# A change to a kernel

A Trainium2 kernel in raw Bass. Each change is traced through the code before it is run; then its result is given, and at the end why.

## The inputs

From the reference program:

~~~python
kernel_name = 'mk_flamingo_gated_d2_seqx_r8_46c3a9'
~~~

The reference program's inputs, by name, type and shape:

~~~text
x: float32 [16, 128, 256]
ctx_2048: float32 [16, 128, 256]
mask_Bx1x2048_fk1: float32 [16, 1, 256]
g_xattn: float32 [2]
g_ffn: float32 [2]
L0_xattn_Wq: float32 [128, 128]
L0_xattn_bq: float32 [128]
L0_xattn_Wk: float32 [128, 128]
L0_xattn_bk: float32 [128]
L0_xattn_Wv: float32 [128, 128]
L0_xattn_bv: float32 [128]
L0_ffn_gate_w: float32 [1024, 256]
L0_ffn_gate_b: float32 [1024]
L0_ffn_val_w: float32 [1024, 256]
L0_ffn_val_b: float32 [1024]
L0_ffn_out_w: float32 [256, 1024]
L0_ffn_out_b: float32 [256]
L1_xattn_q_w: float32 [256, 2048]
L1_xattn_q_b: float32 [2048]
L1_xattn_k_w: float32 [256, 2048]
L1_xattn_k_b: float32 [2048]
L1_xattn_v_w: float32 [256, 2048]
L1_xattn_v_b: float32 [2048]
L1_xattn_ki_w: float32 [256, 2048]
L1_xattn_ki_b: float32 [2048]
L1_xattn_vi_w: float32 [256, 2048]
L1_xattn_vi_b: float32 [2048]
L1_xattn_o_w: float32 [2048, 256]
L1_xattn_o_b: float32 [256]
L1_xattn_nq_s: float32 [2048]
L1_xattn_nkt_s: float32 [2048]
L1_xattn_nki_s: float32 [2048]
L1_ffn_positions: int32 [2, 128]
L1_ffn_ln1_w: float32 [256]
L1_ffn_ln2_w: float32 [256]
L1_ffn_q_w: float32 [3072, 256]
L1_ffn_kv_w: float32 [4160, 256]
L1_ffn_o_w: float32 [256, 2048]
L1_ffn_gate_w: float32 [16, 256]
L1_ffn_w1: float32 [16, 352, 256]
L1_ffn_w2: float32 [16, 256, 176]
L1_ffn_sh_gu_w: float32 [704, 256]
L1_ffn_sh_down_w: float32 [256, 352]
~~~

## The kernel

This version passes the check below. Parts that the changes do not touch are left out, as marked.

~~~python
import numpy as np
from contextlib import ExitStack
import concourse.bass as bass
from concourse import mybir
from concourse.bass import ds
F32 = mybir.dt.float32
F32R = mybir.dt.float32r
BF16 = mybir.dt.bfloat16
ALU = mybir.AluOpType
ACT = mybir.ActivationFunctionType
AX = mybir.AxisListType
P = 128
BATCHES, TOKENS, DIM = 16, 128, 256
KT = DIM // P
# ... lines 15 to 21 left out
class Scope:
    def __init__(self, nc, stack, tag):
        self.nc, self.stack, self.tag, self.sems = nc, stack, tag, []
        stack.callback(self.release)
# ... lines 26 to 29 left out
    def sb(self, name, shape, dt=F32):
        return self.stack.enter_context(self.nc.sbuf_tensor(f"{self.tag}_{name}", shape, dt))
    def ps(self, name, shape, dt=F32):
        return self.stack.enter_context(self.nc.psum_tensor(f"{self.tag}_{name}", shape, dt))
    def sem(self, name):
        self.sems.append(self.nc.alloc_semaphore(f"{self.tag}_{name}"))
        return self.sems[-1]
def after(eng, sem, value):
    if not (isinstance(value, int) and value <= 0):
        eng.wait_ge(sem, value)
# ... lines 40 to 51 left out
    x = stack.enter_context(nc.sbuf_tensor("x_sb", [P, BATCHES, DIM], F32))
    ident = stack.enter_context(nc.sbuf_tensor("ident", [P, P], F32))
# ... lines 54 to 67 left out
    def __init__(self, nc, stack, wkT, wqT, ctxT):
        s = Scope(nc, stack, "hold")
        self.weights = s.sb("wk", [P, HEADS, GW]), s.sb("wq", [P, HEADS, GW])
        self.parts = s.sb("gram", [P, 8 * GW])
        self.bb = s.sb("bb", [P, 2])
        self.ld_w = s.sem("ld_wk"), s.sem("ld_wq")
        self.ld_ct = s.sem("ld_ct")
        self.sources, self.ctxT = (wkT, wqT), ctxT
# ... lines 76 to 86 left out
    def low(self, n, k):
        c = GW * (4 + 2 * n + k)
        return self.parts[:, c:c + GW].bitcast(F32R)
def attend_channels(nc, res, io, gate, work):
    x_sb, ident = res["x"], res["ident"]
    with ExitStack() as stack:
# ... lines 93 to 111 left out
        half = s.sb("half", [P, BATCHES])
# ... lines 113 to 129 left out
        early = prob[0:4, :, :, :].rearrange("p a t n -> p (a t n)")
# ... lines 131 to 141 left out
        ld_x, ld_c, ld_m = ([s.sem(f"{n}{k}") for k in range(2)] for n in ("ld_x", "ld_c", "ld_m"))
        w_hi, w_lo, b_hi, b_ext = s.sem("w_hi"), s.sem("w_lo"), s.sem("b_hi"), s.sem("b_ext")
# ... lines 144 to 164 left out
        FIRST = 4
# ... lines 166 to 631 left out
def bit_linear_ffn(nc, res, gate_w, val_w, out_w, bias, bias_part, out_b, gate, blank_rows, work):
    x_sb, ident = res["x"], res["ident"]
    HID = 4 * DIM
    HT = HID // P
    HALF = HID // 2
    FIRST = 4
# ... lines 638 to 640 left out
        raw = s.sb("raw", [P, 3, KT * HID])
# ... lines 642 to 664 left out
        half = s.sb("half", [P, BATCHES])
# ... lines 666 to 695 left out
        ld_b, ld_s = s.sem("ld_b"), s.sem("ld_s")
        consts_ready, tanh_ready, obt_ready, warm_done = (s.sem(n) for n in ("consts", "tanh", "obt_r", "warm_d"))
# ... lines 698 to 713 left out
        PARTS = ((0, FIRST), (FIRST, BATCHES))
# ... lines 715 to 1121 left out
GB = 4
GROUPS = BATCHES // GB
QUADS = HEADS // 4
GT = GB * TOKENS
# ... lines 1126 to 1128 left out
def prepare_text_free(nc, work, x_sb, ident, xn, ctx_sb, own_T, image_T, rqs, nrqs, ob, g, loads, fetch):
    with ExitStack() as stack:
        s = Scope(nc, stack, "r")
        FIRST = 4
        SPAN = 4 * TOKENS
        raw, rkb = work.turned_context(), work.key_rows()
# ... lines 1135 to 1139 left out
        half = s.sb("half", [P, BATCHES])
# ... lines 1141 to 1150 left out
        ld_c, ld_b = loads
        consts, own = s.sem("consts"), s.sem("own")
# ... lines 1153 to 1375 left out
EXPERTS, EXPERT_HID, SHARED_HID, TOPK = 16, 176, 352, 4
QHD = 192
HALF_HID = EXPERT_HID // 2
W_COLS = KT * 2 * EXPERT_HID
# ... lines 1380 to 1414 stand in the diff
        c = W_COLS * (2 * e + n)
        return self.big[:, c:c + W_COLS]
class QuadWeights:
    def __init__(self, nc, stack, tag, w, key_norm):
        s = Scope(nc, stack, tag)
        self.w, self.key_norm = w, key_norm
        self.qk = s.sb("raw_qk", [P, 2, KT, 4 * HD])
        self.vo = s.sb("raw_vo", [P, KT * 4 * HD])
        self.knorm = s.sb("knorm", [P, 2, 4 * HD])
        self.ld_qk, self.ld_v = s.sem("ld_qk"), s.sem("ld_v")
# ... lines 1425 to 1439 left out
def attend_tokens(nc, x_sb, ident, image_T, own_T, first, cols, gate, work, rqs, nrqs, ln1, before, early):
    QC = 4 * HD
    scale = float(QHD) ** -0.5
    with ExitStack() as stack:
# ... lines 1444 to 1453 left out
        spare = work.weights[1][:, :, :].rearrange("p h c -> p (h c)")
# ... lines 1455 to 1475 left out
        half = s.sb("half", [P, GB])
# ... lines 1477 to 1501 left out
        acc_psum, x_added = s.sem("acc_psum"), s.sem("x_added")
        blank, saved = s.sem("blank"), s.sem("saved")
        ln_own, var_ready, rstd_ready, rms_ready = (s.sem(n) for n in ("ln_own", "var_ready", "rstd_ready", "rms_ready"))
# ... lines 1505 to 1511 stand in the diff
        CENTRE = {4 * g_ + 9: g_ for g_ in range(GROUPS)}
        NORMALISE = {4 * g_ + 10: g_ for g_ in range(GROUPS)}
# ... lines 1514 to 1516 left out
        GAUGE = {7: 0, 11: 1, 15: 2}
        ROOT = {8: 0, 12: 1}
# ... lines 1519 to 1525 stand in the diff
            return k if layer == LAYERS - 1 and isinstance(i, int) and i == QUADS - 1 else None
        def quads(eng, body):
            for layer in range(LAYERS):
                body(layer, 0)
                with eng.Fori(1, QUADS - 1) as i:
# ... lines 1531 to 1559 left out
        with nc.Block() as block:
            @block.sync
            def _(sp):
                sp.dma_start(allb[:, :, :], cols).then_inc(ld_b, 16)
                sp.dma_start(g[:, :], gate.broadcast_to([P, 1])).then_inc(ld_b, 16)
                sp.dma_start(wb, ln1.broadcast_to([P, DIM])).then_inc(ld_n, 16)
# ... lines 1566 to 1577 left out
                def save(g_):
                    sp.wait_ge(x_added, ADDED + g_)
                    b = slice(GB * g_, GB * g_ + GB)
                    sp.dma_start(before[b].rearrange("b p n -> p b n"), x_sb[:, b, :]).then_inc(saved, 16)
# ... lines 1582 to 1592 left out
                sp.wait_ge(x_lo, PAIRS)
# ... lines 1594 to 1599 stand in the diff
                    for part in ("qk", "v", "o"):
                        load(1, i, part)
            @block.scalar
            def _(act):
                act.wait_ge(ld_b, 32)
                act.activation(tg[:, :], g[:, :], ACT.Tanh).then_inc(tanh_ready, 1)
                def split_qk(layer, i, h):
# ... lines 1607 to 1613 left out
                    act.activation(wqkv_h[:, 0:2, :, c], raw_qk[:, :, :, c], ACT.Copy).then_inc(wqk_hi, 1)
# ... lines 1615 to 1620 left out
                def split_o(layer, i, h):
# ... lines 1622 to 1627 left out
                    act.activation(wo_h[:, h, :], raw_vo[:, DIM * h:DIM * h + DIM], ACT.Copy).then_inc(wo_hi, 1)
                def copy_k(t, layer, k):
# ... lines 1630 to 1632 left out
                    if layer == 0:
                        ins = act.activation(o, i_, ACT.Identity, bias=bqk[:, 1, k % 4:k % 4 + 1])
                    else:
                        ins = act.activation(o, i_, ACT.Copy)
                    ins.then_inc(k_ready, 1)
                def exponentials(t, layer, k):
                    g_, p = k // 4, k % 2
                    act.wait_ge(nb_ready, t + 1)
                    for b in range(GB):
                        r = GB * g_ + b
                        ins = act.activation(prob[:, p, b, :], prob[:, p, b, :], ACT.Exp, bias=nb[:, p, b:b + 1],
                                             scale=row_scale[layer][:, r:r + 1], accum_out=sums[:, p, b:b + 1])
                    ins.then_inc(exp_ready, 1)
                def copy_pT(t, k):
                    act.wait_ge(pT_psum, t + 1)
                    after(act, oT_psum, t - 1)
                    act.activation(pT[:, k % 2, :, :], pT_ps[:, :, :], ACT.Copy).then_inc(pT_ready, 1)
                def round_oT(t, layer, k):
                    act.wait_ge(oT_psum, t + 1)
                    after(act, acc_psum, t - 1)
                    if layer == 0:
                        ins = act.activation(oT_h[:, k % 2, :, :], oT_ps[:, :, :], ACT.Identity,
                                             bias=bv[:, k % 4:k % 4 + 1])
                    else:
                        ins = act.activation(oT_h[:, k % 2, :, :], oT_ps[:, :, :], ACT.Copy)
                    ins.then_inc(oT_hi, 1)
# ... lines 1659 to 1665 left out
                def high_x(m):
                    act.wait_ge(turned_psum, m + 1)
                    act.activation(pair_of(own_T, m % 8, 0), turned.rearrange("p k b t -> p k (b t)"), ACT.Copy)\
                        .then_inc(x_hi, 1)
                def high_shared(n):
# ... lines 1671 to 1679 stand in the diff
                    for k in range(16):
                        t = (i + QUADS * layer) * 16 + k
                        now = step(layer, i, k)
                        end = final(layer, i, k)
# ... lines 1684 to 1700 left out
                        if now in CENTRE:
# ... lines 1702 to 1707 stand in the diff
                for h in range(4):
# ... lines 1709 to 1716 left out
            def _(pool):
                pool.memset(half[:, :], -0.5).then_inc(blank, 1)
                pool.memset(evens[:, 0, :], scale).then_inc(blank, 1)
                pool.memset(evens[:, 1, :], -scale).then_inc(blank, 1)
# ... lines 1721 to 1724 left out
                def split_v(layer, i):
                    pool.wait_ge(wv_hi, i + QUADS * layer + 1)
                    pool.tensor_tensor(wqkv_l[:, 2, :, :], raw_vo[:, :].rearrange("p (k c) -> p k c", k=KT),
                                       wqkv_h[:, 2, :, :].bitcast(F32), ALU.subtract).then_inc(wv_lo, 1)
                def scalars(g_):
# ... lines 1730 to 1732 left out
                    pool.tensor_tensor(rstd[:, :], var[:, :], half[:, :], ALU.pow).then_inc(rstd_ready, 1)
# ... lines 1734 to 1741 left out
                    pool.tensor_tensor(rms[:, :], shrunk[:, :], half[:, :], ALU.pow).then_inc(rms_ready, 1)
                def root(g_):
                    pool.wait_ge(var_ready, GROUPS + g_ + 1)
                    pool.wait_ge(xn_ready, BATCHES + GB * g_)
                    pool.tensor_tensor(rstd[:, :], var[:, :], half[:, :], ALU.pow).then_inc(rstd_ready, 1)
                def low_shared(n):
                    pool.wait_ge(gu_hi, n + 1)
                    if n == 0:
                        pool.wait_ge(gw_hi, 1)
                        pool.tensor_tensor(early.gw[:, :, 1, :], early.raw_g[:, :, :], early.gw[:, :, 0, :].bitcast(F32),
# ... lines 1752 to 1757 stand in the diff
                    pool.tensor_tensor(early.expert(e, 1), early.raw_w[n][:, :], early.expert(e, 0).bitcast(F32),
                                       ALU.subtract).then_inc(early_lo, 1)
                def body(layer, i):
                    for k in range(16):
                        t = (i + QUADS * layer) * 16 + k
                        now = step(layer, i, k)
                        end = final(layer, i, k)
                        if now in SCALARS:
                            scalars(SCALARS[now])
                        if end in ROOT:
                            root(ROOT[end])
# ... lines 1769 to 1771 left out
                        pool.tensor_tensor(prob[:, k % 2, :, :], prob[:, k % 2, :, :],
                                           rsum[:, k % 2, :].unsqueeze(2).broadcast_to([P, GB, TOKENS]), ALU.mult)\
# ... lines 1774 to 1785 stand in the diff
                    pe.matmul(out, ah, bh, start=start, stop=False)
# ... lines 1787 to 1846 left out
                def body(layer, i):
                    last = following(layer, i) is None
                    q = i + QUADS * layer
                    for k in range(16):
                        t = q * 16 + k
                        now = step(layer, i, k)
                        end = final(layer, i, k)
# ... lines 1854 to 1909 left out
            def _(dve):
# ... lines 1911 to 1917 left out
                def scale_k(i, h):
# ... lines 1919 to 1921 left out
                    for n in range(2):
                        for kt in range(KT):
                            ins = dve.tensor_tensor(raw_qk[:, 1, kt, c], raw_qk[:, 1, kt, c], knorm[:, n, c], ALU.mult)
# ... lines 1925 to 1978 left out
                def rest_oT(t, layer, k):
                    dve.wait_ge(oT_hi, t + 1)
                    o, i_, hi = oT_l[:, k % 2, :, :], oT_ps[:, :, :], oT_h[:, k % 2, :, :].bitcast(F32)
                    if layer == 0:
                        ins = dve.scalar_tensor_tensor(o, i_, bv[:, k % 4:k % 4 + 1], hi, ALU.add, ALU.subtract)
                    else:
                        ins = dve.tensor_tensor(o, i_, hi, ALU.subtract)
# ... lines 1986 to 2039 left out
                def body(layer, i):
                    last = following(layer, i) is None
                    q = i + QUADS * layer
                    for k in range(16):
                        t = q * 16 + k
                        now = step(layer, i, k)
                        end = final(layer, i, k)
# ... lines 2047 to 2097 left out
def token_attentions(nc, res, work, ctx_in, w, cols, key_norm, out_b, gate, ln1, before, early):
    x_sb, ident = res["x"], res["ident"]
    with ExitStack() as stack:
# ... lines 2101 to 2106 left out
        first = QuadWeights(nc, stack, "cw", w, key_norm)
        with ExitStack() as inner:
# ... lines 2109 to 2113 left out
            loads = ld_c, ld_b = i.sem("ld_c"), i.sem("ld_b")
            def fetch(sp):
                sp.dma_start(ctx_sb[:, :, 0:DIM], ctx_in.rearrange("b p n -> p b n")).then_inc(ld_c, 16)
                sp.dma_start(ob[:, :], out_b.broadcast_to([P, DIM])).then_inc(ld_b, 16)
                sp.dma_start(g[:, :], gate.broadcast_to([P, 1])).then_inc(ld_b, 16)
                first.fetch(sp)
            prepare_text_free(nc, work, x_sb, ident, xn, ctx_sb, own_T, image_T, rqs, nrqs, ob, g, loads, fetch)
        attend_tokens(nc, x_sb, ident, image_T, own_T, first, cols, gate, work, rqs, nrqs, ln1, before, early)
PAIRS_ALL = BATCHES * TOKENS * TOPK
SLOT_TILES = PAIRS_ALL // P + EXPERTS - 1
# ... lines 2124 to 2149 stand in the diff
        self.ld_d = s.sem("ld_d")
        self.ld_e = [s.sem(f"ld_e{k}") for k in range(RAW_BUFS)]
# ... lines 2152 to 2157 stand in the diff
            return self.rows[:, n, :]
        n -= X_OWN
# ... lines 2160 to 2162 left out
        return self.raw[:, :, :].rearrange("p b c -> p (b c)")[:, ROW * n:ROW * n + ROW]
    def fetched(self, eng, t):
        eng.wait_ge(self.x_in[t % X_SEMS], 16 * (t // X_SEMS + 1))
# ... lines 2166 to 2170 left out
    def split_hi(self, act, early, n):
        act.wait_ge(self.ld_e[n % RAW_BUFS], 16 * (n // RAW_BUFS + 1))
        act.activation(early.expert(LATER_EXPERTS[n], 0), self.raw[:, n % RAW_BUFS, :], ACT.Copy).then_inc(self.w_hi, 1)
    def split_lo(self, eng, early, n):
        e = LATER_EXPERTS[n]
# ... lines 2176 to 2182 stand in the diff
    UNITS_S = GROUPS * SH_TILES
    LAST = GROUPS - 1
    PAIRS = BATCHES // 2
    TURNS = (4, 5, 6, 7)
# ... lines 2187 to 2206 stand in the diff
        top = s.sb("top", [P, BATCHES, 8])
        rep = s.sb("rep", [P, BATCHES, PAD])
# ... lines 2209 to 2212 left out
        tri = s.sb("tri", [P, P], BF16)
        ones = s.sb("ones", [P, P], BF16)
        count = s.sb("count", [P, EXPERTS])
        stairs = s.sb("stairs", [P, EXPERTS, EXPERTS])
# ... lines 2217 to 2220 left out
        tile_of = s.sb("tile_of", [P, BATCHES, TOPK])
        lane_of = s.sb("lane_of", [P, BATCHES, TOPK])
# ... lines 2223 to 2230 stand in the diff
        due = s.sb("due", [1, PLANES, Y_BUFS])
        g_ps = [s.ps(f"g{k}", [P, GT]) for k in range(2)]
        u_ps = [s.ps(f"u{k}", [P, GT]) for k in range(2)]
# ... lines 2234 to 2236 left out
        turned = {m: a.rearrange("p (k b t) -> p k b t", k=KT, b=2)
                  for m, a in zip(TURNS, (g_ps[1][:, :], u_ps[1][:, :], acc[:, 0:2, :].rearrange("p b c -> p (b c)"),
# ... lines 2239 to 2245 stand in the diff
        l_psum = s.sem("l_psum")
# ... lines 2247 to 2291 stand in the diff
                pool.memset(e[:, :, EXPERTS:PAD], -1.0).then_inc(consts_set, 1)
                pool.memset(ones[:, :], 1.0).then_inc(consts_set, 1)
                pool.wait_ge(half_set, 1)
                pool.wait_ge(var_ready, 1)
                pool.tensor_tensor(rstd[:, :], var[:, :], half[:, :], ALU.pow).then_inc(rstd_ready, 1)
# ... lines 2297 to 2300 left out
                pool.wait_ge(filled, 16)
# ... lines 2302 to 2307 left out
            def _(pe):
# ... lines 2309 to 2341 left out
                def find(b):
# ... lines 2343 to 2348 left out
                    mm.then_inc(found_psum, 1)
# ... lines 2350 to 2363 left out
                        mm.then_inc(done, 1)
                def down(t):
# ... lines 2366 to 2372 stand in the diff
                        after(pe, x_added, g_)
                    for b in range(GB):
                        ah, al = (a[r, p, P * b:P * b + P] for a in (hid_h, hid_l))
                        pe.matmul(acc[:, b, :], ah, d_h[r, j, :], start=(j == 0 and b % 2 == 0), stop=False,
                                  skip_group_check=True)
                        pe.matmul(acc[:, b, :], ah, d_l[r, j, :], start=False, stop=False, skip_group_check=True)
                        mm = pe.matmul(acc[:, b, :], al, d_h[r, j, :], start=False, stop=(j == SH_TILES - 1),
                                       skip_group_check=True)
                    mm.then_inc(acc_psum, 1)
# ... lines 2382 to 2404 left out
            def _(act):
                def high_x(i):
                    m = TURNS[i]
                    act.wait_ge(turned_psum, i + 1)
                    act.activation(pair_of(xT, m, 0), turned[m].rearrange("p k b t -> p k (b t)"), ACT.Copy).then_inc(x_hi, 1)
                def gates(t):
                    r = slice(0, width(t % SH_TILES))
                    act.wait_ge(g_psum, t + 1)
                    after(act, hid_lo, t - 1)
                    act.activation(silu[r, t % 2, :], g_ps[t % 2][r, :], ACT.Silu).then_inc(silu_ready, 1)
                def round_hid(t):
                    r = slice(0, width(t % SH_TILES))
# ... lines 2417 to 2439 stand in the diff
                act.wait_ge(shifted, 1)
                act.activation(e[:, :, 0:EXPERTS], sh[:, :, :], ACT.Exp).then_inc(exp_ready, 1)
# ... lines 2442 to 2457 stand in the diff
                round_hid(UNITS_S - 1)
                for n in range(10, len(LATER_EXPERTS)):
# ... lines 2460 to 2462 left out
            def _(dve):
                links = [0]
                def chained(ins):
                    links[0] += 1
                    ins.then_inc(own, 1)
                    dve.wait_ge(own, links[0])
                def rest_x(i):
                    m = TURNS[i]
                    dve.wait_ge(x_hi, i + 1)
                    dve.tensor_tensor(pair_of(xT, m, 1), turned[m].rearrange("p k b t -> p k (b t)"),
                                      pair_of(xT, m, 0).bitcast(F32), ALU.subtract).then_inc(x_lo, 1)
                def hidden(t):
                    p, r = t % 2, slice(0, width(t % SH_TILES))
                    dve.wait_ge(silu_ready, t + 1)
                    dve.wait_ge(u_psum, t + 1)
                    after(dve, hid_lo, t - 1)
                    dve.tensor_tensor(hid[r, p, :], silu[r, p, :], u_ps[p][r, :], ALU.mult).then_inc(hid_ready, 1)
                def rest_hid(t):
                    p, r = t % 2, slice(0, width(t % SH_TILES))
                    dve.wait_ge(hid_hi, t + 1)
                    dve.tensor_tensor(hid_l[r, p, :], hid[r, p, :], hid_h[r, p, :].bitcast(F32), ALU.subtract)\
                       .then_inc(hid_lo, 1)
# ... lines 2485 to 2489 left out
                times = steps[:, squared:squared + TABLE]
                lanes = steps[:, squared + TABLE:squared + TABLE + P]
                offset = steps[:, squared + TABLE + P:squared + 2 * TABLE + P]
# ... lines 2493 to 2530 left out
                for b in range(GB):
                    n = GB * LAST + b
                    dve.scalar_tensor_tensor(rows[:, n, 0:DIM], x_sb[:, n, :], rstd[:, b:b + 1], early.ln2[:, :],
# ... lines 2534 to 2542 stand in the diff
                rest_hid(0)
                dve.wait_ge(l_psum, 1)
                chained(dve.tensor_copy(logits[:, :, :], l_ps[:, :, 0, :]))
                chained(dve.tensor_tensor(logits[:, :, :], logits[:, :, :], l_ps[:, :, 1, :], ALU.add))
                chained(dve.tensor_reduce(mx[:, :], logits[:, :, :], AX.X, ALU.max))
                dve.tensor_tensor(sh[:, :, :], logits[:, :, :], mx[:, :].unsqueeze(2).broadcast_to([P, BATCHES, EXPERTS]),
                                  ALU.subtract).then_inc(shifted, 1)
                dve.wait_ge(exp_ready, 1)
                dve.wait_ge(consts_set, 4)
                for b in range(BATCHES):
                    ins = dve.max(top[:, b, :], e[:, b, 0:EXPERTS])
# ... lines 2554 to 2556 left out
                for b in range(BATCHES):
                    ins = dve.match_replace(rep[:, b, :], top[:, b, :], e[:, b, :], -2.0)
# ... lines 2559 to 2566 left out
                dve.tensor_tensor(rows[:, :, DIM:DIM + EXPERTS], sel[:, :, :],
                                  rden[:, :].unsqueeze(2).broadcast_to([P, BATCHES, EXPERTS]), ALU.mult)\
                   .then_inc(meta_ready, 1)
# ... lines 2570 to 2572 left out
                dve.wait_ge(ld_c, 32)
# ... lines 2574 to 2586 left out
                for b in range(BATCHES):
                    ins = dve.max(first4[:, b, :], place[:, b, :])
                chained(ins)
                chained(dve.tensor_scalar(tile_of[:, :, :], first4[:, :, 0:TOPK], 1.0 / P, -64.5 / P, ALU.mult, ALU.add))
                chained(dve.tensor_scalar(tile_of[:, :, :], tile_of[:, :, :], ROUND, None, ALU.add))
                chained(dve.tensor_scalar(tile_of[:, :, :], tile_of[:, :, :], ROUND, None, ALU.subtract))
                chained(dve.scalar_tensor_tensor(lane_of[:, :, :], tile_of[:, :, :], -float(P), first4[:, :, 0:TOPK],
                                                 ALU.mult, ALU.add))
                def locate(b):
# ... lines 2596 to 2604 stand in the diff
                                              ALU.mult, ALU.add))
# ... lines 2606 to 2617 left out
                for t in range(2, UNITS_S):
                    rounds = LOCATE <= t < LOCATE + GROUPS
# ... lines 2620 to 2626 left out
                    if rounds:
                        locate(GB * (t - LOCATE) + 2)
                        locate(GB * (t - LOCATE) + 3)
                    if t == LOCATE + GROUPS:
                        identify()
                    if t >= SH_TILES + 1 and t % SH_TILES == 1:
# ... lines 2633 to 2642 stand in the diff
def routed_experts(nc, x_sb, ident, first, big, before, slots, results, out):
    D_BUFS = 8
    with ExitStack() as stack:
# ... lines 2646 to 2649 left out
        silu = s.sb("silu", [P, 2, EXPERT_HID])
# ... lines 2651 to 2685 left out
        def all_sent(eng):
            for k in range(Y_BUFS):
                eng.wait_ge(sent[k], 16 * len(range(k, NT, Y_BUFS)))
# ... lines 2689 to 2692 left out
        with nc.Block() as block:
            @block.sync
            def _(sp):
                def store(n):
# ... lines 2697 to 2700 left out
                        sp.wait_ge(summed, 1)
# ... lines 2702 to 2707 stand in the diff
                sp.wait_ge(x_kept, GROUPS)
# ... lines 2709 to 2732 left out
            def _(act):
                def gate(t):
# ... lines 2735 to 2764 left out
            def _(pe):
# ... lines 2766 to 2799 left out
                def down(t):
# ... lines 2801 to 2832 left out
            def _(dve):
# ... lines 2834 to 2846 left out
                def rest_x(t):
                    dve.wait_ge(x_hi, t + 1)
                    dve.tensor_tensor(xl[:, t % 3, :, :], xT_of(t), xh[:, t % 3, :, :].bitcast(F32),
                                      ALU.subtract).then_inc(x_lo, 1)
# ... lines 2851 to 2865 left out
                for n in range(GROUPS - 1):
                    w = GB if n < GROUPS - 2 else GB - 1
                    b = slice(GB * n, GB * n + w)
                    for j in range(PLANES):
                        k = PLANES - 1 - j
                        dve.wait_ge(planes_in[PLANES * n + k], 16)
# ... lines 2872 to 2884 stand in the diff
        res = make_resident(nc, stack, io)
        s = Scope(nc, stack, "fill")
        filled = s.sem("filled")
# ... lines 2888 to 2894 stand in the diff
            bit_linear_ffn(nc, res, io["b_gate_w"], io["b_val_w"], io["b_out_w"], io["b_bias"], io["b_bias_part"],
                           io["b_out_b"], io["g_ffn"][0:1, 0:1], (slots, results, io["d_fill"], filled), work)
            token_attentions(nc, res, work, io["ctx"], ((io["c_wq"], io["c_wk"], io["c_wv"], io["c_wo"]),
# ... lines 2898 to 2904 stand in the diff
    out = {"x": f["x"], "ctx": f["ctx_2048"], "mask": f["mask_Bx1x2048_fk1"][:, 0, :]}
# ... lines 2906 to 2961 left out
    w1, w2, sh, sd = f[pre + "w1"], f[pre + "w2"], f[pre + "sh_gu_w"], f[pre + "sh_down_w"]
# ... lines 2963 to 2966 left out
    down = np.zeros((SH_TILES * SH_ROWS, DIM), sd.dtype)
# ... lines 2968 to 2978 left out
    out["d_consts"] = np.concatenate([below, label, np.tile(steps, (P, 1)),
# ... lines 2980 to 2982 left out
def kernel(**inputs):
# ... lines 2984 to 2987 left out
    io = {n: nc.dram_tensor(f"in_{n}", a.shape, mybir.dt.from_np(a.dtype), kind="ExternalInput").ap()
# ... lines 2989 to 2993 left out
~~~

## The check

Each version is built for the chip and then run in the instruction-level simulator with its race detector on. The run must end, and the outputs must be finite and agree with the reference within bounds. A version can fail by a data race, a semaphore race, a deadlock, NaN or inf, wrong values, a read of memory that it has not written, or a refusal by the build. The simulator fills memory that was never written with NaN and refuses most reads of bytes that still belong to an earlier tile. The race detector takes semaphore waits and drains, with what follows from them, as order. Queue order serves between TensorE's matmuls and transposes, except in the row-tile case below; on another engine it does not order a compute instruction's write after an earlier compute instruction's read, whatever the distance. It also counts as data races, when nothing orders them, two engines on one PSUM bank and 32-partition quadrant, reads included; two matmuls from different row tiles of one tiling mode into one bank and quadrant; and two Pool instructions in which different Q7 cores both read or both write the same 16 partitions, the cores being counted from each operand's start partition. A wait on an engine's compute instruction covers its earlier compute instructions. Most reads of SBUF or PSUM bytes last written under another tensor's name are refused, padding included.

## Change 1, to the kernel above

~~~diff
--- before.py
+++ after.py
@@ -1380,35 +1380,33 @@
 D_COLS = 2 * DIM
 ROW = DIM + EXPERTS
 SH_TILES, SH_ROWS = 3, 118
-EARLY_EXPERTS = (14, 15, 6)
+EARLY_EXPERTS = (14, 15)
 class EarlyExpertData:
-    def __init__(self, nc, gate_w, gu_w, expert_w, ln2_w):
-        self.gate_w, self.gu_w, self.expert_w, self.ln2_w = gate_w, gu_w, expert_w, ln2_w
+    def __init__(self, nc, gate_w, gu_w, down_w, expert_w, ln2_w):
+        self.gate_w, self.gu_w, self.down_w, self.expert_w, self.ln2_w = gate_w, gu_w, down_w, expert_w, ln2_w
         floor = (nc.sbuf_base + 31) // 32 * 32
         work, rows_end = 2 * HEADS * GW + 8 * GW + 2, EXPERTS * 2 * W_COLS + BATCHES * ROW
-        gu, d, half = 2 * KT * SHARED_HID, SH_TILES * DIM, 2 * GT
+        gu, d = 2 * KT * SHARED_HID, SH_TILES * DIM
         def at(name, shape, dt, where):
             return nc.alloc_sbuf_tensor_at(f"early_{name}", shape, dt, offset=where)
         def low(name, shape, dt, words):
             return at(name, shape, dt, floor + 4 * words)
+        x_at = -(-work // 8) * 8
         self.big = low("big", [P, EXPERTS * 2 * W_COLS], F32R, 0)
-        self.x = low("x", [P, GROUPS, 2, KT, GT], F32R, -(-work // 8) * 8)
+        self.x = low("x", [P, GROUPS, 2, KT, GT], F32R, x_at)
+        self.silu = low("silu", [P, 2, GT], F32, x_at + GROUPS * 2 * KT * GT)
         self.rows = low("rows", [P, BATCHES, ROW], F32, EXPERTS * 2 * W_COLS)
         self.gu_h = low("gu_h", [P, gu], F32R, rows_end)
         self.gu_l = low("gu_l", [P, gu], F32R, rows_end + gu)
-        self.d_h = low("d_h", [SH_ROWS, d], F32R, rows_end + 2 * gu)
-        self.d_l = low("d_l", [SH_ROWS, d], F32R, rows_end + 2 * gu + d)
-        self.hid_h = low("hid_h", [P, 2, GT], F32R, rows_end + 2 * (gu + d))
-        self.hid_l = low("hid_l", [P, 2, GT], F32R, rows_end + 2 * (gu + d) + half)
-        self.raw_d = low("raw_d", [SH_ROWS, d], F32, rows_end + 2 * (gu + d + half))
-        self.silu = low("silu", [P, 2, GT], F32, rows_end + 2 * (gu + d + half) + d)
         self.raw_gu = low("raw_gu", [P, gu], F32, 0)
+        self.raw_w = [low(f"raw_w{n}", [P, W_COLS], F32, gu + W_COLS * n) for n in range(len(EARLY_EXPERTS))]
         self.ln2 = low("ln2", [P, DIM], F32, BATCHES * TOKENS + GB * DIM)
+        self.d_h = low("d_h", [SH_ROWS, d], F32R, 6 * 2 * W_COLS)
+        self.raw_d = low("raw_d", [SH_ROWS, d], F32, 6 * 2 * W_COLS + d)
         top = nc.sbuf_top
         self.gw = at("gw", [P, KT, 2, EXPERTS], F32R, top - 256)
         self.raw_g = at("raw_g", [P, KT, EXPERTS], F32, top - 384)
-        self.raw_w = [low("raw_w0", [P, W_COLS], F32, gu), at("raw_w1", [P, W_COLS], F32, top - 384 - 4 * W_COLS),
-                      at("raw_w2", [P, W_COLS], F32, top - 384 - 8 * W_COLS)]
+        self.d_l = at("d_l", [SH_ROWS, d], F32R, top - 384 - 4 * d)
     def half_gu(self, a, n):
         return a[:, KT * SHARED_HID * n:KT * SHARED_HID * n + KT * SHARED_HID]
     def expert(self, e, n):
@@ -1505,7 +1503,7 @@
         scalar_own, nbias_ready, ln_ready, xn_ready = (s.sem(n) for n in ("scalar_own", "nbias_ready", "ln_ready",
                                                                           "xn_ready"))
         turned_psum, x_hi, x_lo = s.sem("turned_psum"), s.sem("x_hi"), s.sem("x_lo")
-        ld_s, gw_hi, gu_hi, e_hi, early_lo = (s.sem(n) for n in ("ld_s", "gw_hi", "gu_hi", "e_hi", "early_lo"))
+        ld_s, gw_hi, gu_hi, d_hi, e_hi, early_lo = (s.sem(n) for n in ("ld_s", "gw_hi", "gu_hi", "d_hi", "e_hi", "early_lo"))
         ADDED = GROUPS * (QUADS - 1) + 1
         MEASURE = {4 * g_ + 7: g_ for g_ in range(GROUPS)}
         SCALARS = {4 * g_ + 8: g_ for g_ in range(GROUPS)}
@@ -1519,7 +1517,7 @@
         SHRINK = {9: 0, 13: 1}
         FLIP = {10: 0, 11: 1, 14: 2, 15: 3}
         HALVE = {6: 0, 7: 1}
-        PARTS = {8: 0, 9: 1, 12: 2}
+        DOWN, PARTS = 8, {9: 0, 12: 1}
         def step(layer, i, k):
             return {(0, QUADS - 1): k, (1, 0): 16 + k}.get((layer, i)) if isinstance(i, int) else None
         def final(layer, i, k):
@@ -1594,6 +1592,7 @@
                 sp.dma_start(early.raw_gu[:, :], early.gu_w).then_inc(ld_s, 16)
                 for n in range(len(EARLY_EXPERTS)):
                     sp.dma_start(early.raw_w[n][:, :], early.expert_w[EARLY_EXPERTS[n]]).then_inc(ld_s, 16)
+                sp.dma_start(early.raw_d[:, :], early.down_w).then_inc(ld_s, 16)
                 sp.dma_start(early.raw_g[:, :, :], early.gate_w).then_inc(ld_s, 16)
                 sp.dma_start(early.ln2[:, :], early.ln2_w.broadcast_to([P, DIM])).then_inc(ld_n, 16)
                 with sp.Fori(1, QUADS) as i:
@@ -1671,9 +1670,11 @@
                     if n == 0:
                         act.wait_ge(wqk_lo, 4 * WHOLE)
                         act.wait_ge(wo_lo, 4 * WHOLE)
-                        act.wait_ge(ld_s, 16 * (2 + len(EARLY_EXPERTS)))
+                        act.wait_ge(ld_s, 16 * (3 + len(EARLY_EXPERTS)))
                         act.activation(early.gw[:, :, 0, :], early.raw_g[:, :, :], ACT.Copy).then_inc(gw_hi, 1)
                     act.activation(early.half_gu(early.gu_h, n), early.half_gu(early.raw_gu, n), ACT.Copy).then_inc(gu_hi, 1)
+                def high_down():
+                    act.activation(early.d_h[:, :], early.raw_d[:, :], ACT.Copy).then_inc(d_hi, 1)
                 def high_expert(n):
                     act.activation(early.expert(EARLY_EXPERTS[n], 0), early.raw_w[n][:, :], ACT.Copy).then_inc(e_hi, 1)
                 def body(layer, i):
@@ -1702,6 +1703,8 @@
                             centre(CENTRE[now])
                         if end in HALVE:
                             high_shared(HALVE[end])
+                        if end == DOWN:
+                            high_down()
                         if end in PARTS:
                             high_expert(PARTS[end])
                 split_v(0, 0)
@@ -1752,6 +1755,10 @@
                                            ALU.subtract).then_inc(early_lo, 1)
                     pool.tensor_tensor(early.half_gu(early.gu_l, n), early.half_gu(early.raw_gu, n),
                                        early.half_gu(early.gu_h, n).bitcast(F32), ALU.subtract).then_inc(early_lo, 1)
+                def low_down():
+                    pool.wait_ge(d_hi, 1)
+                    pool.tensor_tensor(early.d_l[:, :], early.raw_d[:, :], early.d_h[:, :].bitcast(F32), ALU.subtract)\
+                        .then_inc(early_lo, 1)
                 def low_expert(n):
                     e = EARLY_EXPERTS[n]
                     pool.wait_ge(e_hi, n + 1)
@@ -1774,12 +1781,14 @@
                             .then_inc(prob_ready, 1)
                         if end in HALVE:
                             low_shared(HALVE[end])
+                        if end == DOWN:
+                            low_down()
                         if end in PARTS:
                             low_expert(PARTS[end])
                 split_v(0, 0)
                 quads(pool, body)
                 root(2)
-                pool.wait_ge(early_lo, 3 + len(EARLY_EXPERTS))
+                pool.wait_ge(early_lo, 4 + len(EARLY_EXPERTS))
             @block.tensor
             def _(pe):
                 def product(out, ah, al, bh, bl, start, stop):
@@ -2124,26 +2133,30 @@
 X_OWN, X_LOOSE = BATCHES, 16
 X_EARLY, X_AHEAD, X_BUFS = 14, 26, 40
 X_SEMS = 8
-RAW_BUFS = 5
+RAW_BUFS = 3
 IN_FLIGHT = 3
 TABLE = 80
 PLANE = BATCHES * TOKENS
 PLANES = 4
 Y_BUFS = 4
-LATER_EXPERTS = (0, 1, 2, 3, 4, 5, 7, 8, 9, 10, 11, 12, 13)
+LATER_EXPERTS = (0, 1, 2, 3, 4, 5, 7, 8, 9, 10, 11, 12, 6, 13)
 LOWERED = 9
+RAW_ROOM = 5
+FIRST_DOWN = 2 * (2 * KT * SHARED_HID)
 class ExpertWeights:
     def __init__(self, nc, stack, w, w2):
         s = Scope(nc, stack, "mw")
         self.w, self.w2 = w, w2
         self.rows = s.sb("rows", [P, X_OWN, ROW])
         self.down = s.sb("down", [HALF_HID, EXPERTS * D_COLS])
-        self.raw = s.sb("raw", [P, RAW_BUFS, W_COLS])
+        self.raw = s.sb("raw", [P, RAW_ROOM, W_COLS])
+        self.hid_l = nc.alloc_sbuf_tensor_at("hid_l", [P, 2, GT], F32R, offset=nc.sbuf_base - 4 * 2 * W_COLS)
         self.tg = s.sb("tg", [P, 1])
         self.until = s.sb("until", [1, PLANES, Y_BUFS], mybir.dt.int32)
         self.etab = s.sb("etab", [P, 2, TABLE], mybir.dt.int32)
         self.pick = s.sb("pick", [P, TABLE, EXPERTS], BF16)
         self.loose = s.sb("loose", [P, X_LOOSE * ROW])
+        self.hid_h = nc.alloc_sbuf_tensor_at("hid_h", [P, 2, GT], F32R, offset=nc.sbuf_base - 4 * 2 * GT)
         self.ids = s.sb("ids", [P, TABLE], mybir.dt.int32)
         self.dest = s.sb("dest", [P, TABLE], mybir.dt.int32)
         self.x_in = [s.sem(f"x_in{k}") for k in range(X_SEMS)]
@@ -2152,6 +2165,11 @@
         self.w_hi, self.w_lo, self.w_last = s.sem("w_hi"), s.sem("w_lo"), s.sem("w_last")
     def load(self, sp, n):
         sp.dma_start(self.raw[:, n % RAW_BUFS, :], self.w[LATER_EXPERTS[n]]).then_inc(self.ld_e[n % RAW_BUFS], 16)
+    def drained(self, sp, n):
+        if n < LOWERED:
+            sp.wait_ge(self.w_lo, n + 1)
+        else:
+            sp.wait_ge(self.w_last, n - LOWERED + 1)
     def tile(self, t):
         n = t % X_BUFS
         if n < X_OWN:
@@ -2176,7 +2194,7 @@
         eng.wait_ge(self.w_hi, n + 1)
         eng.tensor_tensor(early.expert(e, 1), self.raw[:, n % RAW_BUFS, :], early.expert(e, 0).bitcast(F32), ALU.subtract)\
            .then_inc(self.w_lo if n < LOWERED else self.w_last, 1)
-def sort_and_share(nc, x_sb, ident, first, early, down_w, consts, gate, slots, filled):
+def sort_and_share(nc, x_sb, ident, first, early, consts, gate, slots, filled):
     PAD = EXPERTS + 4
     DEEP = 8
     LABEL = 127 * P
@@ -2187,20 +2205,19 @@
     xT, rows, gw = early.x, early.rows, early.gw
     gu_h, gu_l = (a[:, :].rearrange("p (n k c) -> p n k c", n=2, k=KT) for a in (early.gu_h, early.gu_l))
     d_h, d_l = (a[:, :].rearrange("p (j c) -> p j c", j=SH_TILES) for a in (early.d_h, early.d_l))
-    hid_h, hid_l, silu = early.hid_h, early.hid_l, early.silu
+    hid_h, hid_l, silu = first.hid_h, first.hid_l, early.silu
     hid = silu
     with ExitStack() as stack:
         s = Scope(nc, stack, "e")
         cons = s.sb("cons", [P, P + BATCHES * TOPK])
         steps = s.sb("steps", [P, EXPERTS * EXPERTS + 3 * TABLE + P])
         g = s.sb("g", [P, 1])
-        spare = s.sb("spare", [P, DIM])
         stats = s.sb("stats", [P, GB, 6])
         mv = s.sb("mv", [P, GB, 2])
         var = s.sb("var", [P, GB])
         half = s.sb("half", [P, GB])
         rstd = s.sb("rstd", [P, GB])
-        logits = spare[:, :].rearrange("p (b e) -> p b e", b=BATCHES)
+        logits = s.sb("logits", [P, BATCHES, EXPERTS])
         mx = s.sb("mx", [P, BATCHES])
         sh = s.sb("sh", [P, BATCHES, EXPERTS])
         e = s.sb("e", [P, BATCHES, PAD])
@@ -2223,8 +2240,6 @@
         lanes_end, names_end = DEEP * TOPK * P // 2, DEEP * TOPK * (P + TABLE) // 2
         in_lane = first.loose[:, 0:lanes_end].bitcast(BF16).rearrange("p (n k c) -> p n k c", n=DEEP, k=TOPK)
         named = first.loose[:, lanes_end:names_end].bitcast(BF16).rearrange("p (n k c) -> p n k c", n=DEEP, k=TOPK)
-        in_tile = [a.bitcast(BF16)[:, 0:TOPK * TABLE].rearrange("p (k c) -> p k c", k=TOPK)
-                   for a in (spare[:, :], stairs[:, :, :].rearrange("p a b -> p (a b)"))]
         wanted = sel[:, :, :].rearrange("p b e -> p (b e)")[:, 0:2 * TABLE].rearrange("p (v c) -> p v c", v=2)
         passed = s.sb("passed", [P, TABLE, EXPERTS + 1], BF16)
         owner = s.sb("owner", [1, TABLE])
@@ -2239,7 +2254,7 @@
                                           acc[:, 2:4, :].rearrange("p b c -> p (b c)")))}
         n_ps = l_ps[:, 0, 0, :]
         f_ps = l_ps[:, :, :, :].rearrange("p b a e -> p (b a e)")[:, 0:TABLE]
-        ld_c, ld_t, ld_s = s.sem("ld_c"), s.sem("ld_t"), s.sem("ld_s")
+        ld_c, ld_t = s.sem("ld_c"), s.sem("ld_t")
         half_set, own_stats, var_ready, rstd_ready = (s.sem(n) for n in ("half_set", "own_stats", "var_ready",
                                                                          "rstd_ready"))
         xn_ready, turned_psum, x_hi, x_lo = s.sem("xn_ready"), s.sem("turned_psum"), s.sem("x_hi"), s.sem("x_lo")
@@ -2247,45 +2262,40 @@
         consts_set, own, shifted, exp_ready = s.sem("consts_set"), s.sem("own"), s.sem("shifted"), s.sem("exp_ready")
         tanh_ready, tri_ready, chosen_ready = s.sem("tanh_ready"), s.sem("tri_ready"), s.sem("chosen_ready")
         c_psum, n_psum = s.sem("c_psum"), s.sem("n_psum")
-        meta_ready, d_hi, d_lo = s.sem("meta_ready"), s.sem("d_hi"), s.sem("d_lo")
+        meta_ready = s.sem("meta_ready")
         lane_ready, named_ready = s.sem("lane_ready"), s.sem("named_ready")
-        tile_ready = s.sem("tile_ready")
         found_psum, ids_ready, rows_stored = s.sem("found_psum"), s.sem("ids_ready"), s.sem("rows_stored")
         g_psum, u_psum, silu_ready, hid_ready = s.sem("g_psum"), s.sem("u_psum"), s.sem("silu_ready"), s.sem("hid_ready")
         hid_hi, hid_lo, acc_psum, x_added = s.sem("hid_hi"), s.sem("hid_lo"), s.sem("acc_psum"), s.sem("x_added")
         table_own = s.sem("table_own")
         TALLY, LOCATE = 3, 3
-        FREE = {6: 1, 7: 2, 8: 2, 9: 3, 10: GROUPS, 11: GROUPS, 12: GROUPS}
+        FREE = {6: 1, 7: 2, 8: 2, 9: 3, 10: GROUPS, 11: GROUPS}
         HIGH = {2: (2, 3), 3: (4, 5), 4: (6,), 7: (7,), 8: (8,), 10: (9,)}
-        LAST_DOWN = 2 * KT * SHARED_HID
         def width(j):
             return min(SH_ROWS, SHARED_HID - SH_ROWS * j)
         def room(eng, n):
             if n in FREE:
                 eng.wait_ge(u_psum, SH_TILES * FREE[n])
+            if n > max(FREE):
+                eng.wait_ge(acc_psum, UNITS_S)
+                eng.wait_ge(hid_lo, UNITS_S)
         with nc.Block() as block:
             @block.sync
             def _(sp):
-                sp.dma_start(early.raw_d[:, :], down_w).then_inc(ld_s, 16)
                 sp.dma_start(cons[:, :], consts[:, 0:P + BATCHES * TOPK]).then_inc(ld_c, 16)
                 sp.dma_start(steps[:, :], consts[:, P + BATCHES * TOPK:]).then_inc(ld_c, 16)
                 sp.dma_start(g[:, :], gate.broadcast_to([P, 1])).then_inc(ld_t, 16)
                 for n in range(RAW_BUFS):
                     first.load(sp, n)
+                sp.dma_start(first.down[:, FIRST_DOWN:], first.w2[:, FIRST_DOWN:]).then_inc(first.ld_d, 16)
                 sp.wait_ge(meta_ready, 1)
                 sp.wait_ge(xn_ready, GB)
                 sp.dma_start(slots[1:1 + BATCHES * TOKENS, :].rearrange("(g p b) c -> p g b c", g=GROUPS, b=GB),
                              rows[:, :, :].rearrange("p (g b) c -> p g b c", b=GB))\
                     .then_inc(rows_stored, 16)
                 for n in range(RAW_BUFS, len(LATER_EXPERTS)):
-                    sp.wait_ge(first.w_lo, n - RAW_BUFS + 1)
+                    first.drained(sp, n - RAW_BUFS)
                     first.load(sp, n)
-                sp.wait_ge(u_psum, UNITS_S)
-                sp.dma_start(first.down[:, 0:LAST_DOWN], first.w2[:, 0:LAST_DOWN]).then_inc(first.ld_d, 16)
-                sp.wait_ge(acc_psum, UNITS_S)
-                sp.wait_ge(hid_lo, UNITS_S)
-                sp.wait_ge(d_lo, 1)
-                sp.dma_start(first.down[:, LAST_DOWN:], first.w2[:, LAST_DOWN:]).then_inc(first.ld_d, 16)
             @block.gpsimd
             def _(pool):
                 pool.memset(half[:, :], -0.5).then_inc(half_set, 1)
@@ -2366,7 +2376,6 @@
                     (g_, j), p = divmod(t, SH_TILES), t % 2
                     r = slice(0, width(j))
                     if t == 0:
-                        pe.wait_ge(d_lo, 1)
                         pe.wait_ge(x_lo, len(TURNS))
                     pe.wait_ge(hid_lo, t + 1)
                     if j == 0:
@@ -2417,23 +2426,14 @@
                     act.wait_ge(hid_ready, t + 1)
                     after(act, acc_psum, t - 1)
                     act.activation(hid_h[r, t % 2, :], hid[r, t % 2, :], ACT.Copy).then_inc(hid_hi, 1)
-                def name(b):
-                    act.wait_ge(tile_ready, b + 1)
-                    after(act, found_psum, b - DEEP + 1)
-                    for k in range(TOPK):
-                        c = P + b + BATCHES * k
-                        ins = act.activation(named[:, b % DEEP, k, :], in_tile[b % 2][:, k, :], ACT.Copy, scale=cons[:, c:c + 1])
-                    ins.then_inc(named_ready, 1)
                 high_x(0)
                 high_x(1)
                 gates(0)
-                act.wait_ge(ld_s, 16)
-                act.activation(early.d_h[:, :], early.raw_d[:, :], ACT.Copy).then_inc(d_hi, 1)
-                act.wait_ge(ld_c, 32)
-                act.activation(tri[:, :], cons[:, 0:P], ACT.Copy).then_inc(tri_ready, 1)
                 high_x(2)
                 high_x(3)
                 round_hid(0)
+                act.wait_ge(ld_c, 32)
+                act.activation(tri[:, :], cons[:, 0:P], ACT.Copy).then_inc(tri_ready, 1)
                 first.split_hi(act, early, 0)
                 act.wait_ge(xn_ready, GB)
                 first.split_hi(act, early, 1)
@@ -2442,16 +2442,9 @@
                 act.wait_ge(ld_t, 16)
                 act.activation(first.tg[:, :], g[:, :], ACT.Tanh).then_inc(tanh_ready, 1)
                 for t in range(1, UNITS_S):
-                    rounds = LOCATE <= t < LOCATE + GROUPS
                     gates(t)
-                    if rounds:
-                        name(GB * (t - LOCATE))
-                        name(GB * (t - LOCATE) + 1)
                     if t >= 2:
                         round_hid(t - 1)
-                    if rounds:
-                        name(GB * (t - LOCATE) + 2)
-                        name(GB * (t - LOCATE) + 3)
                     for n in HIGH.get(t, ()):
                         room(act, n)
                         first.split_hi(act, early, n)
@@ -2534,9 +2527,6 @@
                                              ALU.mult, ALU.mult).then_inc(xn_ready, 1)
                 rest_x(0)
                 rest_x(1)
-                dve.wait_ge(d_hi, 1)
-                dve.tensor_tensor(early.d_l[:, :], early.raw_d[:, :], early.d_h[:, :].bitcast(F32), ALU.subtract)\
-                   .then_inc(d_lo, 1)
                 hidden(0)
                 rest_x(2)
                 rest_x(3)
@@ -2596,9 +2586,11 @@
                     after(dve, found_psum, b - DEEP + 1)
                     dve.tensor_tensor(in_lane[:, b % DEEP, :, :], lane_of[:, b, :].unsqueeze(2).broadcast_to([P, TOPK, P]),
                                       lanes.unsqueeze(1).broadcast_to([P, TOPK, P]), ALU.is_equal).then_inc(lane_ready, 1)
-                    after(dve, named_ready, b - 1)
-                    dve.tensor_tensor(in_tile[b % 2], tile_of[:, b, :].unsqueeze(2).broadcast_to([P, TOPK, TABLE]),
-                                      times.unsqueeze(1).broadcast_to([P, TOPK, TABLE]), ALU.is_equal).then_inc(tile_ready, 1)
+                    for k in range(TOPK):
+                        c = P + b + BATCHES * k
+                        ins = dve.tensor_scalar(named[:, b % DEEP, k, :], times, tile_of[:, b, k:k + 1], cons[:, c:c + 1],
+                                                ALU.is_equal, ALU.mult)
+                    ins.then_inc(named_ready, 1)
                 def identify():
                     dve.wait_ge(found_psum, BATCHES)
                     chained(dve.tensor_scalar(wanted[:, 0, :], f_ps.bitcast(mybir.dt.int32), 2.0 ** -16, 1.0 - LABEL,
@@ -2633,10 +2625,13 @@
                         add_group(t // SH_TILES - 1)
                     if t >= UNITS_S - 3:
                         tables(t - UNITS_S + 3)
+                first.split_lo(dve, early, LOWERED)
                 rest_hid(UNITS_S - 1)
-                for n in range(LOWERED, len(LATER_EXPERTS)):
+                for n in range(LOWERED + 1, LOWERED + 3):
                     first.split_lo(dve, early, n)
                 add_group(GROUPS - 1)
+                for n in range(LOWERED + 3, len(LATER_EXPERTS)):
+                    first.split_lo(dve, early, n)
                 dve.wait_ge(first.w_last, len(LATER_EXPERTS) - LOWERED)
                 dve.wait_ge(table_own, 7 + Y_BUFS)
                 dve.wait_ge(x_added, GROUPS)
@@ -2702,6 +2697,7 @@
                     if n == GROUPS - 1:
                         sp.wait_ge(summed, len(SUMS))
                     sp.dma_start(out[b].rearrange("b p n -> p b n"), x_sb[:, b, :]).then_inc(stored, 16)
+                sp.dma_start(first.down[:, 0:FIRST_DOWN], first.w2[:, 0:FIRST_DOWN]).then_inc(first.ld_d, 16)
                 for g_ in range(GROUPS):
                     after(sp, x_kept, g_)
                     sp.dma_start(x0[:, :, :], before[GB * g_:GB * g_ + GB].rearrange("b p n -> p b n")).then_inc(ld_x0, 16)
@@ -2872,13 +2868,13 @@
                         after(dve, added, PLANES * n + j)
                         dve.tensor_tensor(x_sb[:, b, :], x_sb[:, b, :], pl[PLANES * n + k][:, 0:w, :], ALU.add)\
                            .then_inc(added, 1)
-def expert_layer(nc, res, early, down_w, expert_w, expert_d, consts, slots, results, filled, gate, before, out):
+def expert_layer(nc, res, early, expert_w, expert_d, consts, slots, results, filled, gate, before, out):
     x_sb, ident = res["x"], res["ident"]
     with ExitStack() as middle:
         m = Scope(nc, middle, "w")
         m.sb("all", [P, EXPERTS * 2 * W_COLS], F32R)
         first = ExpertWeights(nc, middle, expert_w, expert_d)
-        sort_and_share(nc, x_sb, ident, first, early, down_w, consts, gate, slots, filled)
+        sort_and_share(nc, x_sb, ident, first, early, consts, gate, slots, filled)
         routed_experts(nc, x_sb, ident, first, early.big, before, slots, results, out)
 def gated_layers(nc, io, out):
     with ExitStack() as stack:
@@ -2888,7 +2884,7 @@
         slots = nc.dram_tensor("token_rows", (1 + BATCHES * TOKENS, ROW), F32, kind="Internal").ap()
         results = nc.dram_tensor("slot_results", (PLANES * PLANE + Y_BUFS * P, DIM), F32, kind="Internal").ap()
         before = nc.dram_tensor("x_before", (BATCHES, TOKENS, DIM), F32, kind="Internal").ap()
-        early = EarlyExpertData(nc, io["d_gate_w"], io["d_gu_w"], io["d_expert_w"], io["d_ln2"])
+        early = EarlyExpertData(nc, io["d_gate_w"], io["d_gu_w"], io["d_down_w"], io["d_expert_w"], io["d_ln2"])
         with ExitStack() as held:
             work = KeyWork(nc, held, io["c_wkT"], io["c_wqT"], io["ctxT"])
             attend_channels(nc, res, io, io["g_xattn"][0:1, 0:1], work)
@@ -2898,7 +2894,7 @@
                                                         (io["d_wq"], io["d_wk"], io["d_wv"], io["d_wo"])),
                              io["c_cols"], (io["c_nq"], io["c_nk"]), io["c_ob"], io["g_xattn"][0:1, 1:2], io["d_ln1"],
                              before, early)
-        expert_layer(nc, res, early, io["d_down_w"], io["d_expert_w"], io["d_expert_d"], io["d_consts"], slots, results,
+        expert_layer(nc, res, early, io["d_expert_w"], io["d_expert_d"], io["d_consts"], slots, results,
                      filled, io["g_ffn"][0:1, 1:2], before, out)
 def lay_out(inputs):
     f = {n: np.ascontiguousarray(v) for n, v in inputs.items()}
~~~

### Trace

**1. The hunks.**
- EarlyExpertData: expert 6 leaves the early set. `d_h` and `raw_d` move into `big`, `d_l` to the top, `silu` behind `x`, `raw_w1` behind `raw_w0`. `hid_h` and `hid_l` leave the class.
- attend_tokens: semaphore `d_hi`, `DOWN = 8`, PARTS {9:0, 12:1}, a `raw_d` load on `ld_s`, `high_down`, `low_down`, new totals.
- ExpertWeights: RAW_BUFS 3 in room for 5, `hid_l` in the tail of `raw`, `hid_h` in the tail of `loose`, `drained`, new LATER order.
- sort_and_share: `spare`, `in_tile`, `name`, `tile_ready`, `ld_s`, `d_hi` and `d_lo` go. FREE loses 12. The `down` tail loads early, `tri` moves, DVE writes `named`, the split_lo tail is reordered.
- routed_experts loads `down[:, 0:FIRST_DOWN]`. The remaining hunks change signatures.

**2. Addresses, in words from the floor.** W_COLS = 704, gu = 1408, d = 768, rows_end = 22528+4352 = 26880. `gu_h` is 26880..28288 and `gu_l` 28288..29696. `down` is 26880..35072. FIRST_DOWN = 2816, so the early DMA writes 29696..35072. Does anything live there? The old `d_h`, `d_l`, `hid_h`, `hid_l`, `raw_d` and `silu` filled exactly that range, and all six have moved. `gu_l` ends on its first word, so the load clears it.

**3. hid_l.** `raw` is 35072..38592. `offset=nc.sbuf_base - 4 * 2 * W_COLS` gives 37184..38208. Slots 0..2 end at 37184, so `n % 3` never touches it. The `raw` bytes are a multiple of 32 (14080), so no padding shifts the offset.

**4. hid_h.** `loose` has 16*272 = 4352 words. The last 1024 are 3328..4352. lanes_end = 2048 and names_end = 8*4*208/2 = 3328. It meets `named` without overlap, and 17408 B is also a multiple of 32.

**5. silu and x.** HEADS and GW are in left-out lines. FREE restricts x_at: expert 11 (15488..16896) needs all groups, expert 9 (end 14080) only two, so x_at is about 9984..10750. If HEADS*GW = 4096 with GW = 256, then work = 10242, x_at = 10248, x ends at 18440 and `silu` at 19464. Expert 12 ends at 18304, below `silu`. Expert 13 (18304..19712) overlaps it, and early expert 14 starts at 19712. Expert 13 is n = 13, and `if n > max(FREE)` waits for acc_psum 12 and hid_lo 12. hid_lo 12 is the last read of `hid`, so that overlay is ordered.

**6. d_h and raw_d.** `d_h` is 8448..9216, `raw_d` 9216..9984. Expert 5 ends at 8448. Expert 6 (8448..9856) is now n = 12, behind acc_psum 12, the last use of `d_h`. Expert 7 (9856..) overlaps only the 128-word tail of `raw_d`, last read by `low_down` in the earlier block. Its end, 9984, stays below x_at.
Is the region free when `raw_d` is loaded? It lies in `work.parts`. The load follows `sp.wait_ge(x_lo, PAIRS)`. The old code wrote expert 6 there only at end 12. Whether attend_tokens still uses `parts` stands in left-out lines; the printed use is `work.weights[1]`.

**7. raw_w1.** It takes 2112..2816. `raw_w0` already covered 1408..2112, 64 words past 2048, in the same phase, and `ln2` starts at 3072. No printed user of the range remains.

**8. d_l.** It sits at top-384-3072 B and now stays live through the last down. The old top buffers were dead by then. In attend_tokens it needs less than the old 5632 B. Does the sort stack reach it? The resident and scratch sizes are partly left out, so no total can be formed. This stays open.

**9. Early counts.** `ld_s`: gu, two raw_w, raw_d and raw_g give 5*16 = 80 = 16*(3+2). `early_lo`: gw 1, gu 2, d 1, experts 2, which is 6 = 4+2. `low_down` waits for `d_hi`, and the Pool end wait orders both halves before the block ends. The removed `d_lo` wait on PE is replaced by that. Pool operands all start at partition 0, so cores do not mix.

**10. Raw ring on three slots.** Loads 0..2 are immediate. Load 3 waits for meta_ready and w_lo 1. ACT asks for n = 3 at t = 2. Could that lock? meta_ready comes from DVE before its t = 2 loop, and the ACT exp it needs is issued before the ACT loop. In the printed lines it needs nothing from ACT at t = 2. Middle: load 9 waits w_lo 7, asked at t = 10. Load 11 waits w_lo 9, the last of the LOWERED ones. The Pool lines issuing those are left out.

**11. The tail.** Load 12 calls drained(9), w_last 1. DVE issues `split_lo(LOWERED)` before `rest_hid(UNITS_S - 1)`; it needs w_hi 10, set at ACT t = 10. ACT then runs round_hid(11), n = 10 and n = 11 (both in FREE, u_psum 12). For n = 12 it waits hid_lo 12, issued by DVE before lo(10). PE down(11) needs hid_lo 12, and its group needs x_added 3, given at t = 10. Load 13 needs w_last 2, which is lo(10), waiting w_hi 11. DVE lo(12) and lo(13) follow add_group(3). No cycle. ld_e[0] wants 80 for n = 12: loads 0, 3, 6, 9, 12. w_last ends at 5 = 14-9. A low split waits for the high one, so reuse waits for both readers. LATER plus EARLY names all 16 experts.

**12. named on DVE.** `tensor_scalar(named, times, tile_of[:, b, k:k+1], cons[:, c:c+1], is_equal, mult)` has two fp32 [P,1] pointer scalars. The Trainium skill's Vector engine page requires equal dtypes, and they are. `tile_of` was written by chained instructions. `cons` follows `dve.wait_ge(ld_c, 32)`. Slot reuse follows `after(dve, found_psum, b - DEEP + 1)`. The increment on the fourth covers the earlier three. The value, label or zero in bf16, is the same as before. No printed user of `tile_ready` or `spare` is left.

**13. tri and ld_d.** `tri` moves behind high_x(2), high_x(3) and round_hid(0). Those need turned blocks and hid_ready 1, earlier than routing. The PE wait for `tri_ready` is left out, and its use belongs to counting after selection. `ld_d` still totals 32, now across two blocks. The second DMA overwrites `gu_h` and `gu_l` only after the sort block. The final `ld_d` wait is left out.

**14. Weighing.** The printed sums, aliases and waits agree exactly. Remaining risks are `d_l` against the sort stack, `raw_d` in `parts`, and the unseen `ld_d` wait. The riskiest new access is the expert 6 and 13 splits over `d_h` and `silu`, closed by `eng.wait_ge(acc_psum, UNITS_S)` and `eng.wait_ge(hid_lo, UNITS_S)`. The forecast is a pass; if not, a data race is likeliest.

Verdict before the run: it passes the check (chance of passing: 79 in 100).

### Result

The version passed the check. It also gave the right result on a Trainium2 chip.

## Why change 1 passed

A near version failed with a data race:

~~~text
RaceCondition: Single-core race (core 0)
READ(early_gu_l_74) without proper synchronization with prior op WRITE(mw_down) that updates mw_ld_d to 16, but this READ only waited on mw_ld_d >= 0 since its last clear or decrement (68 increments before that are not counted). The prior op is SDMA packets on HWDGE queue of SP (qSPDynamicHW) engines 0,1,2,3,4,5,6,7,8,9,10 (#311 on engine 0).
Prior Instruction I-19157 :  SP DMACopy out=[dt.float32@mw_down_set+1408:[[8192, 88], [1, 6784]]] in=[dt.float32@in_d_expert_d_set+1408:[[8192, 88], [1, 6784]]] queue=qSPDynamicHW mode=Copy oob_is_err=True cce_op=AluOpType.bypass single_packet=False ant_dge_precooked=True  update:S[mw_ld_d]+=16
[cut]
~~~

From that version to this one:

~~~diff
--- before.py
+++ after.py
@@ -2143,5 +2143,5 @@
 LOWERED = 9
 RAW_ROOM = 5
-FIRST_DOWN = 2 * KT * SHARED_HID
+FIRST_DOWN = 2 * (2 * KT * SHARED_HID)
 class ExpertWeights:
     def __init__(self, nc, stack, w, w2):
@@ -2166,4 +2166,9 @@
     def load(self, sp, n):
         sp.dma_start(self.raw[:, n % RAW_BUFS, :], self.w[LATER_EXPERTS[n]]).then_inc(self.ld_e[n % RAW_BUFS], 16)
+    def drained(self, sp, n):
+        if n < LOWERED:
+            sp.wait_ge(self.w_lo, n + 1)
+        else:
+            sp.wait_ge(self.w_last, n - LOWERED + 1)
     def tile(self, t):
         n = t % X_BUFS
@@ -2290,5 +2295,5 @@
                     .then_inc(rows_stored, 16)
                 for n in range(RAW_BUFS, len(LATER_EXPERTS)):
-                    sp.wait_ge(first.w_lo, n - RAW_BUFS + 1)
+                    first.drained(sp, n - RAW_BUFS)
                     first.load(sp, n)
             @block.gpsimd
@@ -2621,8 +2626,11 @@
                     if t >= UNITS_S - 3:
                         tables(t - UNITS_S + 3)
+                first.split_lo(dve, early, LOWERED)
                 rest_hid(UNITS_S - 1)
-                for n in range(LOWERED, len(LATER_EXPERTS)):
+                for n in range(LOWERED + 1, LOWERED + 3):
                     first.split_lo(dve, early, n)
                 add_group(GROUPS - 1)
+                for n in range(LOWERED + 3, len(LATER_EXPERTS)):
+                    first.split_lo(dve, early, n)
                 dve.wait_ge(first.w_last, len(LATER_EXPERTS) - LOWERED)
                 dve.wait_ge(table_own, 7 + Y_BUFS)
~~~

The easiest place to break was the early load `sp.dma_start(first.down[:, FIRST_DOWN:], ...)`, issued before the shared expert's matmuls. `down` starts at word 26880, where `gu_h` also starts. Each of `gu_h` and `gu_l` holds 2 * 2 * 352 = 1408 words, so they fill `down` columns 0 to 2816. `FIRST_DOWN = 2 * (2 * KT * SHARED_HID)` is 2816, so the load begins where `gu_l` ends. The old tenants behind it (`d_h`, `d_l`, `hid_h`, `hid_l`, `raw_d`, `silu`, together 5376 words) have all moved away. Columns 0 to 2816 are loaded only in `routed_experts`.

The near version had `FIRST_DOWN = 2 * KT * SHARED_HID`, 1408. Its message shows the write at `mw_down_set+1408` with 6784 columns, 8192 - 1408, so it covers all the columns of `gu_l`, on 88 partitions. The reader of `early_gu_l` had waited on `mw_ld_d >= 0` only; it is likely a gate or up matmul. The printed part of the message does not name that instruction.

The deciding rule comes from the message: a DMA's write and a compute engine's read of shared bytes must be ordered, by waits and drains or what follows from them. The addresses come from the code. The old kernel loaded `down[:, 0:LAST_DOWN]`, with `LAST_DOWN` 1408, only after `u_psum` reached `UNITS_S`, and the rest later still, which protected `gu_l`.

The trace in hindsight. The forecast was right. Step 2 decided it: 29696 is both the end of `gu_l` and the first word written, and that boundary is exactly what the near version missed. Step 14 ranks the expert 6 and 13 splits as riskiest; the near run shows a failure at the boundary of step 2. Step 5 assumes HEADS*GW = 4096; steps 6, 7 and 8 rest on left-out users of `parts`, of words 2112 to 2816 and of the top of SBUF; steps 10 and 13 leave the Pool low splits, the `tri_ready` wait and the final `ld_d` wait unseen. The pass settles these doubts for the checker; the correct result on the chip is one run's evidence.

To carry over. When a load into a buffer laid over older tensors is moved earlier, compute the end of every tensor still being read in that range, high and low halves both, and compare it with the load's first column.
